# A change to a kernel

A Trainium2 kernel in raw Bass. Each change is traced through the code before it is run; then its result is given, and at the end why.

## The inputs

From the reference program:

~~~python
kernel_name = 'mk_early_fusion_embed_d1_tok_img1024_r4_407cf3'
~~~

The reference program's inputs, by name, type and shape:

~~~text
x: float32 [8, 1, 256, 256]
x_txt: int32 [8, 128]
L0_tok_vector_field: float32 [256, 256, 2]
L0_tok_nabla_w: float32 [2, 1, 3, 3]
L0_tok_div_w: float32 [1, 2, 3, 3]
L0_txt_emb: float32 [8000, 256]
L0_txt_Wq: float32 [4, 256, 256]
L0_txt_Wk: float32 [4, 256, 256]
L0_txt_Wv: float32 [4, 256, 256]
L0_txt_Wc: float32 [4, 256, 256]
L0_txt_W1: float32 [4, 256, 1024]
L0_txt_b1: float32 [4, 1024]
L0_txt_W2: float32 [4, 1024, 256]
L0_txt_b2: float32 [4, 256]
L0_txt_g1: float32 [4, 256]
L0_txt_be1: float32 [4, 256]
L0_txt_g2: float32 [4, 256]
L0_txt_be2: float32 [4, 256]
L0_attn_sink_bias: float32 []
L0_attn_Wq: float32 [256, 256]
L0_attn_bq: float32 [256]
L0_attn_Wk: float32 [64, 256]
L0_attn_bk: float32 [64]
L0_attn_Wv: float32 [64, 256]
L0_attn_bv: float32 [64]
L0_attn_Wo: float32 [256, 256]
L0_attn_bo: float32 [256]
L0_ffn_W_fc: float32 [1024, 256]
L0_ffn_W_proj: float32 [256, 1024]
~~~

## The kernel

This version passes the check below. Parts that the changes do not touch are left out, as marked.

~~~python
from contextlib import ExitStack
import numpy as np
import concourse.bass as bass
from concourse import mybir
F32 = mybir.dt.float32
BF16 = mybir.dt.bfloat16
I32 = mybir.dt.int32
U32 = mybir.dt.uint32
ALU = mybir.AluOpType
ACT = mybir.ActivationFunctionType
AX = mybir.AxisListType
P = 128
B, IMG = 8, 256
D, KC = 256, 2
SEQ = 128
VOCAB = 8000
LAYERS, TH, TKD, M = 4, 16, 16, 1024
MC = M // P
TOK = IMG + SEQ
TT = TOK // P
WIN, FH, FKV, HD = 64, 8, 2, 32
EPS = 1e-5
ITERS = 10
PAIRS = B // 2
RPP = IMG // 64
SLOTS = 2 * ITERS
HALF = 8
MASKED = -65536.0
STEPS, BETA, FIRES = 5, 0.9, 1.0
def spikes_of(y):
    mem, n = np.float32(0), 0
    for _ in range(STEPS):
        reset = np.float32(mem > np.float32(FIRES))
        mem = np.float32(np.float32(np.float32(BETA) * mem) + y) - reset * np.float32(FIRES)
        n += int(mem > np.float32(FIRES))
    return n
def least_drive(n):
    lo, hi = np.float32(0.0).view(np.int32), np.float32(8.0).view(np.int32)
    while hi - lo > 1:
        mid = np.int32((int(lo) + int(hi)) // 2)
        lo, hi = (lo, mid) if spikes_of(mid.view(np.float32)) >= n else (mid, hi)
    return float(hi.view(np.float32))
LEVELS = [least_drive(n) for n in range(1, STEPS + 1)]
POS = [0, 1, 4, 5, 2, 3, 6, 7]
SCALE_T = float(TKD) ** -0.5
SCALE_F = float(HD) ** -0.5
ORDER = [("A", 0), ("A", 1), ("F", 0), ("A", 2), ("F", 1), ("A", 3), ("F", 2), ("F", 3)]
SLOTS_IN = {"A": 3, "F": 2}
def build(nc, d, out):
    with ExitStack() as ctx:
        def sb(name, shape, dt=F32):
            return ctx.enter_context(nc.sbuf_tensor(name, shape, dt))
        def ps(name, shape, dt=F32):
            return ctx.enter_context(nc.psum_tensor(name, shape, dt))
        def sem(name):
            return ctx.enter_context(nc.semaphore(name))
        filtered = nc.dram_tensor("filtered", (2, B, IMG, IMG), F32, kind="Internal").ap()
        ident = sb("ident", [P, P])
        ident_h = sb("ident_h", [P, P], BF16)
        up_shift = sb("up_shift", [P, P])
        down_shift = sb("down_shift", [P, P])
        edge = sb("edge", [1, P])
        ones = sb("ones", [P, 4 * P])
        mask = sb("mask", [P, 2, 4, P], BF16)
        head_mask = sb("head_mask", [P, HALF])
        ones_pad = sb("ones_pad", [P, 2, 2 * TKD])
        pow_half = sb("pow_half", [P, 4])
        row_mask = sb("row_mask", [P, 4])
        pair_mask = sb("pair_mask", [P, 2])
        bq_m = sb("bq_m", [P, KC, 2])
        eps_c = sb("eps_c", [P, 4])
        pe = sb("pe", [P, D])
        taps = sb("taps", [P, 36])
        taps_std = sb("taps_std", [P, 36])
        taps_diff = sb("taps_diff", [P, 36])
        general_f = sb("general_f", [P, 1])
        general = sb("general", [P, 1], I32)
        tokens = sb("tokens", [P, B], I32)
        tok_f = sb("tok_f", [P, B])
        tok_neg = sb("tok_neg", [P, B])
        tok_idx = sb("tok_idx", [P, B], U32)
        h = sb("h", [P, B, D])
        w_attn = sb("w_attn", [P, KC, 4 * D])
        w1 = sb("w1", [P, KC, M])
        w2 = sb("w2", [P, MC, D])
        vecs = sb("vecs", [P, 5, D])
        b1 = sb("b1", [P, MC])
        hT = sb("hT", [P, KC, D])
        qT = sb("qT", [P, KC, D])
        km_all = sb("km", [P, KC * 2 * HALF * P])
        km = km_all[:].rearrange("p (g t h k) -> p g t h k", g=KC, t=2, h=HALF)
        v = sb("v", [P, 2, TH, 2 * TKD])
        prob = sb("prob", [P, 2, HALF, P])
        probT = sb("probT", [P, HALF, P])
        neg_max = sb("neg_max", [P, TT, HALF])
        rden = sb("rden", [P, 2, KC, P])
        attnT = sb("attnT", [P, KC, D])
        hidT = sb("hidT", [P, MC, D])
        stats = sb("stats", [P, TT, 6])
        mv = sb("mv", [P, TT, 2])
        var_eps = sb("var_eps", [P, TT])
        rstd = sb("rstd", [P, TT])
        o_all = sb("o_all", [P, PAIRS, RPP, IMG])
        vf = sb("vf", [P, 2, RPP, IMG])
        vq = sb("vq", [P, 2, RPP, IMG])
        u = sb("u", [P, RPP, IMG + 1])
        f3 = sb("f3", [P, 3, RPP, IMG])
        fa, fb, q_st = f3[:, 0], f3[:, 1], f3[:, 2]
        p1 = sb("p1", [P, RPP, IMG])
# ... lines 110 to 122 left out
        x = sb("x", [P, 2, TT, D])
        km_as = lambda k: km_all[:, k * TT * D:(k + 1) * TT * D]
        xn = km_as(0).rearrange("p (t n) -> p t n", t=TT)
        attn_f = km_as(1).rearrange("p (t n) -> p t n", t=TT)
# ... lines 127 to 142 left out
        def ringed(t):
            return t[:, 0:4 * (IMG + 2)].rearrange("p (r c) -> p r c", r=4)
# ... lines 145 to 154 left out
        ps_s = [ps(f"ps_s{i}", [P, HALF, P]) for i in range(2)]
# ... lines 156 to 158 left out
        quad = [s_flat[0][:, 0:512], s_flat[0][:, 512:1024], s_flat[1][:, 0:512], s_flat[1][:, 512:1024]]
# ... lines 160 to 182 left out
        def _(sp):
# ... lines 184 to 186 left out
            sp.dma_start(pe[:], d["pe"]).then_inc(s["l_tok"], 16)
            sp.dma_start(w_attn[:], d["w_attn"][0]).then_inc(s["l_attn"], 16)
            load_images = lambda k: sp.dma_start(o_all[:, k], d["o"][2 * k:2 * k + 2].rearrange("b (p r) c -> (b p) r c", r=RPP))
            load_images(0).then_inc(s["l_img"], 16)
# ... lines 191 to 209 left out
                def ring_rows(t, done):
                    sp.dma_start(t[1:P, 0], t[0:P - 1, 2]).then_inc(done, 16)
                    sp.dma_start(t[0:P - 1, 3], t[1:P, 1]).then_inc(done, 16)
# ... lines 213 to 224 left out
            def store_pair(l):
                sp.wait_ge(s["act_img"], l + 1)
                dst = filtered[0].rearrange("(a b) (p r) c -> a (b p) r c", b=2, r=RPP)
                dst = dst[l] if isinstance(l, int) else dst[bass.ds(l, 1)].rearrange("a p r c -> p (a r) c")
                sp.dma_start(dst, f_out[:]).then_inc(s["st_img"], 16)
            with sp.Fori(0, LAYERS - 1) as l:
                sp.wait_ge(s["pe_wc"], 4 * l + 4)
                sp.dma_start(w_attn[:], d["w_attn"][bass.ds(l + 1, 1)].rearrange("a p c n -> p (a c) n")).then_inc(s["l_attn"], 16)
                sp.wait_ge(s["pe_ff1"], 16 * l + 16)
                sp.dma_start(w1[:], d["w1"][bass.ds(l + 1, 1)].rearrange("a p c n -> p (a c) n")).then_inc(s["l_w1"], 16)
# ... lines 235 to 242 left out
            def load_x(b, j):
                src = filtered[bass.ds(which, 1), bass.ds(b, 1)].rearrange("w b (t p) c -> p (w b t) c", p=P)
                sp.dma_start(x[:, j, 0:2], src).then_inc(l_x[j], 16)
            sp.wait_ge(s["st_img"], 16 * (LAYERS - 1) + 16)
            for j in range(2):
                load_x(j, j)
            store_pair(LAYERS - 1)
            sp.wait_ge(s["st_img"], 16 * LAYERS + 16)
            def store(b, j):
                sp.wait_ge(s["f_out"], b + 3)
                sp.dma_start(out_v[bass.ds(b, 1)].rearrange("b p t n -> p (b t) n"), res[:, j]).then_inc(s["st_out"], 16)
# ... lines 254 to 262 left out
        N_CONST = 13 + 4
        N_CONST_ALL = N_CONST + 2 + 9 + 3
        @block.gpsimd
        def _(pool):
            c = 0
            def const(ins):
                nonlocal c
                ins.then_inc(s["c_pool"], 1)
                c += 1
                pool.wait_ge(s["c_pool"], c)
# ... lines 273 to 286 left out
            for b in range(B):
                rows = pool.indirect_dma_start(h[:, b, :], None, d["emb"], bass.IndirectOffsetOnAxis(ap=tok_idx[:, b:b + 1], axis=0))
                rows.then_inc(s["g_emb_first" if b < 2 else "g_emb"], 16)
                if b == 1:
                    const(pool.memset(v[:], 0.0))
                    const(pool.memset(ones_pad[:], 0.0))
                    for o in range(2):
                        const(pool.memset(ones_pad[:, o, TKD * o:TKD * o + TKD], 1.0))
                    assert c == N_CONST
            pool.wait_ge(s["g_emb_first"], 32)
            pool.wait_ge(s["g_emb"], 16 * (B - 2))
            const(pool.memset(mask[:], 0.0))
            const(pool.tensor_copy(ident_h[:], ident[:]))
            for first in range(2):
                for half in range(2):
                    m = mask[64 * half:64 * half + 64, first]
                    const(pool.affine_select(out=m, in_=m, compare_op=ALU.is_gt, fill=MASKED, base=0, pattern=[[0, 4], [1, P]], channel_multiplier=-1))
                    const(pool.affine_select(out=m, in_=m, compare_op=ALU.is_ge, fill=MASKED, base=WIN, pattern=[[0, 4], [-1, P]], channel_multiplier=1))
                    if first and half == 0:
                        const(pool.affine_select(out=m, in_=m, compare_op=ALU.is_ge, fill=MASKED, base=-WIN, pattern=[[0, 4], [1, P]], channel_multiplier=0))
            const(pool.memset(v_f[:, :, :, HD:], 1.0))
            for t in (xnT[:, :, 0:WIN], kT_f[:, :, 0:WIN]):
                const(pool.memset(t, 0.0))
            assert c == N_CONST_ALL
            with pool.Fori(0, 2 * LAYERS * PAIRS) as n:
                pool.wait_ge(s["dve_stat"], n + 1)
                pool.tensor_tensor(var_eps[:, 0:2], mv[:, 0:2, 1], eps_c[:, 0:2], ALU.add).then_inc(s["pool_eps"], 1)
                pool.wait_ge(s["pool_eps"], n + 1)
                pool.tensor_tensor(rstd[:, 0:2], var_eps[:, 0:2], pow_half[:, 0:2], ALU.pow).then_inc(s["pool_rstd"], 1)
            with pool.Fori(0, 2 * B) as n:
                pool.wait_ge(s["f_stat"], n + 1)
                pool.tensor_tensor(var_eps[:], mv[:, :, 1], eps_c[:, 0:TT], ALU.add).then_inc(s["f_eps"], 1)
                pool.wait_ge(s["f_eps"], n + 1)
                pool.tensor_tensor(rstd[:], var_eps[:], pow_half[:, 0:TT], ALU.pow).then_inc(s["f_rstd"], 1)
        @block.tensor
        def _(pe_):
            mm, tr = pe_.matmul, pe_.transpose
            def filter_slot(l, k):
                if k % 2 == 0:
                    pe_.wait_ge(s["act_tanh"], ITERS * l + k // 2 + 1)
                    mm(halo[:, 0], up_shift[:], u[:, 0, 0:IMG], start=True, stop=False)
                    mm(halo[:, 0], edge[:], ones[0:1, 0:IMG], start=False, stop=True).then_inc(s["pe_halo"], 1)
                else:
                    pe_.wait_ge(s["dve_flux"], ITERS * l + k // 2 + 1)
                    mm(halo[:, 1], down_shift[:], p1[:, RPP - 1], start=True, stop=True).then_inc(s["pe_halo"], 1)
            def turn_h(l, place, bank):
                what, i = ORDER[place]
                pe_.wait_ge(s["h_ready"] if what == "A" else s["dve_ln1"], 4 * l + i + 1)
                for t in range(2):
                    for c in range(KC):
                        last = tr(bank[:, D * c + P * t:D * c + P * t + P], h[:, 2 * i + t, P * c:P * c + P], ident[:])
                last.then_inc(s["pe_hT"], 1)
            def scores(l, i, n):
                t, g = n // 2, n % 2
                if n == 0:
                    pe_.wait_ge(s["act_q"], 4 * l + i + 1)
                if n < 2:
                    pe_.wait_ge(s["act_k"], 8 * l + 2 * i + g + 1)
                for half in range(2):
                    last = mm(ps_s[g][:, 4 * half:4 * half + 4].rearrange("p h k -> p (h k)"), qT[:, g, P * t:P * t + P],
                              km[:, g, t, 4 * half:4 * half + 4].rearrange("p h k -> p (h k)"), start=True, stop=True)
                last.then_inc(s["pe_s"], 1)
            def turn_probs(l, i, n, done):
                pe_.wait_ge(s["act_exp"], 16 * l + 4 * i + n + 1)
                if n == 0:
                    pe_.wait_ge(s["dve_ff2"], 4 * l + done + 1)
                    pe_.wait_ge(s["dve_wc"], 4 * l + i + 1)
                for hh in range(HALF):
                    last = tr(t_heads[:, hh], prob[:, n % 2, hh], ident[:])
                last.then_inc(s["pe_pT"], 1)
            def attend(l, i, n):
                t, g = n // 2, n % 2
                pe_.wait_ge(s["act_pT"], 16 * l + 4 * i + n + 1)
                if n == 0:
                    pe_.wait_ge(s["act_v"], 4 * l + i + 1)
                for den in range(2):
                    for o in range(2):
                        for j in range(4):
                            hh = 2 * j + o
                            w = ones_pad[:, o] if den else v[:, t, HALF * g + hh]
                            last = mm(sums[t][32 * j:32 * j + 32, D * den + P * g:D * den + P * g + P], w, probT[:, hh],
                                      start=(o == 0), stop=(o == 1), skip_group_check=True)
                if g == 1:
                    last.then_inc(s["pe_o"], 1)
            def project(dst, w, m):
                for c in range(KC):
                    last = mm(dst, w_attn[:, c, D * w + P * m:D * w + P * m + P], hT[:, c], start=(c == 0), stop=(c == KC - 1))
                return last
            def ff1(l, i, ms):
                for m in ms:
                    for c in range(KC):
                        last = mm(quad[(m // 2 + 1) % 4][:, D * (m % 2):D * (m % 2) + D], w1[:, c, P * m:P * m + P], hT[:, c], start=(c == 0), stop=(c == KC - 1))
                    if m % 2:
                        last.then_inc(s["pe_ff1"], 1)
            def head(l, place):
                what, i = ORDER[place]
                pe_.wait_ge(s["act_hT"], 8 * l + place + 1)
                if what == "A":
                    if i == 0:
                        pe_.wait_ge(s["l_attn"], 16 * l + 16)
                    project(quad[2][:, 0:D], 1, 0).then_inc(s["pe_k"], 1)
                    project(quad[1][:, 0:D], 0, 0)
                    project(quad[1][:, D:2 * D], 0, 1).then_inc(s["pe_q"], 1)
                else:
                    if i == 0:
                        pe_.wait_ge(s["l_w1"], 16 * l + 16)
                    ff1(l, i, range(4))
            def part_a(l, i, place, done, slot, after_f):
                if place == 0 or after_f:
                    head(l, place)
                if place == 0 or after_f:
                    filter_slot(l, slot)
                project(quad[3][:, 0:D], 1, 1).then_inc(s["pe_k"], 1)
                for t in range(2):
                    for c in range(KC):
                        last = mm(ps_m[:, D * t:D * t + D], hT[:, c, P * t:P * t + P], w_attn[:, c, 2 * D:3 * D], start=(c == 0), stop=(c == KC - 1))
                last.then_inc(s["pe_v"], 1)
                scores(l, i, 0)
                scores(l, i, 1)
                filter_slot(l, slot + 1)
                turn_probs(l, i, 0, done)
                scores(l, i, 2)
                attend(l, i, 0)
                turn_probs(l, i, 1, done)
                scores(l, i, 3)
                attend(l, i, 1)
                filter_slot(l, slot + 2)
                turn_probs(l, i, 2, done)
                attend(l, i, 2)
                turn_probs(l, i, 3, done)
                turn_h(l, place + 1, quad[3])
                attend(l, i, 3)
                filter_slot(l, slot + 3)
                head(l, place + 1)
                pe_.wait_ge(s["dve_attn"], 8 * l + 2 * i + 2)
                for t in range(2):
                    for c in range(KC):
                        last = mm(ps_t[:, 1, D * t:D * t + D], attnT[:, c, P * t:P * t + P], w_attn[:, c, 3 * D:4 * D], start=(c == 0), stop=(c == KC - 1))
                last.then_inc(s["pe_wc"], 1)
            def part_f(l, i, place, slot, after_f):
                if after_f:
                    filter_slot(l, slot)
                    turn_h(l, place, ps_m)
                    head(l, place)
                ff1(l, i, range(4, MC))
                filter_slot(l, slot + 1)
                if place + 1 < len(ORDER) and ORDER[place + 1][0] == "A":
                    turn_h(l, place + 1, ps_m)
# ... lines 435 to 439 left out
                for t in range(2):
                    mm(ps_t[:, 0, D * t:D * t + D], ones[0:1, 0:P], vecs[0:1, 2], start=True, stop=False)
                    for m in range(MC):
                        if t == 0 and m % 2 == 0:
                            pe_.wait_ge(s["act_ff1"], 16 * l + 4 * i + m // 2 + 1)
                        last = mm(ps_t[:, 0, D * t:D * t + D], hidT[:, m, P * t:P * t + P], w2[:, m], start=False, stop=(m == MC - 1))
                last.then_inc(s["pe_ff2"], 1)
            pe_.wait_ge(s["c_pool"], N_CONST)
            with pe_.Fori(0, LAYERS) as l:
                turn_h(l, 0, ps_m)
                slot = done = 0
                for place, (what, i) in enumerate(ORDER):
                    after_f = place > 0 and ORDER[place - 1][0] == "F"
                    if what == "A":
                        part_a(l, i, place, done, slot, after_f)
                    else:
                        part_f(l, i, place, slot, after_f)
                        done += 1
# ... lines 458 to 475 left out
            def tile_turn(n, t):
                pe_.wait_ge(s["f_exp_4"], TT * n + t + 1)
                if t == 0:
                    pe_.wait_ge(s["f_v"], n + 1)
                for hh in range(FH):
                    if hh == 4:
                        pe_.wait_ge(s["f_exp"], TT * n + t + 1)
                    last = tr(t_heads[:, hh], prob[:, t % 2, hh], ident[:])
                    if hh == 3:
                        last.then_inc(s["f_pT_ps_4"], 1)
                last.then_inc(s["f_pT_ps"], 1)
            def tile_attend(n, t):
                pe_.wait_ge(s["f_pT"], TT * n + t + 1)
                if t:
                    pe_.wait_ge(s["f_attn"], TT * n + t)
                for hh in range(FH):
                    for half in range(2):
                        at = 33 * POS[hh]
                        last = mm(ps_m[WIN * half:WIN * half + WIN, at:at + 33], probT[:, hh, WIN * half:WIN * half + WIN],
                                  v_f[:, 2 * t + half, POS[hh] // 4], start=True, stop=True)
                last.then_inc(s["f_o"], 1)
            def turn_rows(n, src, made, done):
                pe_.wait_ge(made, n + 1)
                for c in range(KC):
                    for t in range(TT):
                        last = tr(quad[2 + c][:, P * t:P * t + P], src[:, t, P * c:P * c + P], ident[:])
                last.then_inc(done, 1)
            def turn_x(n):
                turn_rows(n, xn, s["f_xn"], s["f_xnT_ps"])
            def turn_x2(n, j):
                turn_rows(n, xn2[:, j], s["f_xn2"], s["f_xn2T_ps"])
# ... lines 507 to 573 left out
            def two_batches(g, last_two):
                for j in range(2):
                    fuse_a(2 * g + j, j)
                for j in range(2):
                    fuse_f(2 * g + j, j, last_two)
            turn_x(0)
            with pe_.Fori(0, B // 2 - 1) as g:
                two_batches(g, False)
            two_batches(B // 2 - 1, True)
        @block.scalar
        def _(act):
            A = act.activation
            pending = []
            def flush():
                while pending:
                    pending.pop(0)()
            def filter_slot(l, k):
                if k % 2 == 0:
                    return
                def later():
                    act.wait_ge(s["dve_div"], ITERS * l + k // 2 + 1)
                    if k < SLOTS - 1:
                        A(u[:, :, 0:IMG], fa, ACT.Tanh).then_inc(s["act_tanh"], 1)
                    else:
                        act.wait_ge(s["st_img"], 16 * l + 16)
                        A(f_out[:], fa, ACT.Copy, scale=2.0).then_inc(s["act_img"], 1)
                pending.append(later)
            def exps(l, i, n):
                act.wait_ge(s["dve_max"], 16 * l + 4 * i + n + 1)
                for hh in range(HALF):
                    last = A(prob[:, n % 2, hh], ps_s[n % 2][:, hh], ACT.Exp, scale=-1.0, bias=neg_max[:, n % 2, hh:hh + 1])
                last.then_inc(s["act_exp"], 1)
            def probs_out(l, i, n):
                act.wait_ge(s["pe_pT"], 16 * l + 4 * i + n + 1)
                A(probT[:].rearrange("p h k -> p (h k)"), t_flat, ACT.Copy).then_inc(s["act_pT"], 1)
            def h_out(l, place, bank):
                act.wait_ge(s["pe_hT"], 8 * l + place + 1)
                A(hT[:].rearrange("p c n -> p (c n)"), bank, ACT.Copy).then_inc(s["act_hT"], 1)
            def keys_out(l, i, g):
                act.wait_ge(s["pe_k"], 8 * l + 2 * i + g + 1)
                for hh in range(HALF):
                    last = A(km[:, g, :, hh], quad[2 + g][:, 0:D].rearrange("p (t k) -> p t k", t=2), ACT.Copy, scale=head_mask[:, hh:hh + 1])
                last.then_inc(s["act_k"], 1)
            def part_a(l, i, place, slot):
                n = 4 * l + i + 1
                keys_out(l, i, 0)
                act.wait_ge(s["pe_q"], n)
                A(qT[:].rearrange("p c n -> p (c n)"), quad[1], ACT.Copy, scale=-SCALE_T).then_inc(s["act_q"], 1)
                flush()
                keys_out(l, i, 1)
                act.wait_ge(s["pe_v"], n)
                for t in range(2):
                    src = ps_m[:, D * t:D * t + D].rearrange("p (j o k) -> p j o k", o=2, k=TKD)
                    dst = v[:, t].rearrange("p (j o) k -> p j o k", o=2)
                    for o in range(2):
                        last = A(dst[:, :, o, TKD * o:TKD * o + TKD], src[:, :, o], ACT.Copy)
                last.then_inc(s["act_v"], 1)
                filter_slot(l, slot)
                flush()
                exps(l, i, 0)
                exps(l, i, 1)
                probs_out(l, i, 0)
                probs_out(l, i, 1)
                filter_slot(l, slot + 1)
                flush()
                exps(l, i, 2)
                if slot % 2:
                    probs_out(l, i, 2)
                    exps(l, i, 3)
                else:
                    exps(l, i, 3)
                    probs_out(l, i, 2)
                probs_out(l, i, 3)
                h_out(l, place + 1, quad[3])
                filter_slot(l, slot + 2)
                flush()
            def part_f(l, i, place, slot):
                act.wait_ge(s["l_bc"], 16 * l + 16)
                for m in range(MC):
                    if m == 4:
                        flush()
                    if m % 2 == 0:
                        act.wait_ge(s["pe_ff1"], 16 * l + 4 * i + m // 2 + 1)
                    last = A(hidT[:, m], quad[(m // 2 + 1) % 4][:, D * (m % 2):D * (m % 2) + D], ACT.Relu, bias=b1[:, m:m + 1])
                    if m % 2:
                        last.then_inc(s["act_ff1"], 1)
                filter_slot(l, slot)
                flush()
                next_a = place + 1 < len(ORDER) and ORDER[place + 1][0] == "A"
                if next_a:
                    h_out(l, place + 1, ps_m[:])
                filter_slot(l, slot + 1)
                flush()
                if place + 1 < len(ORDER) and not next_a:
                    h_out(l, place + 1, ps_m[:])
            act.wait_ge(s["c_general"], 1)
            with act.If(act.value_load(general[0:1, 0:1], min_val=0, max_val=1) > 0):
                own = gen_u[:, 1:3, 1:IMG + 1]
                def sigmoid(src, count):
                    act.wait_ge(s["gen_u_done"], count)
                    A(own, src, ACT.Tanh).then_inc(s["gen_tanh"], 1)
                    act.wait_ge(s["gen_tanh"], count)
                    A(own, own, ACT.Copy, scale=0.5, bias=0.5).then_inc(s["gen_u_done"], 1)
                act.wait_ge(s["gen_zero"], 1)
                with act.Fori(0, B) as b:
# ... lines 679 to 687 left out
            act.wait_ge(s["c_scaled"], 1)
            with act.Fori(0, LAYERS) as l:
                h_out(l, 0, ps_m[:])
                A(u[:, :, 0:IMG], o_all[:, bass.ds(l, 1)].rearrange("p a r c -> p (a r) c"), ACT.Tanh).then_inc(s["act_tanh"], 1)
# ... lines 692 to 698 left out
            def tile_exps(n, t):
                act.wait_ge(s["f_max"], TT * n + t + 1)
                for hh in range(FH):
                    last = A(prob[:, t % 2, hh], ps_s[t % 2][:, hh], ACT.Exp, bias=neg_max[:, t, hh:hh + 1])
                    if hh == 3:
                        last.then_inc(s["f_exp_4"], 1)
                last.then_inc(s["f_exp"], 1)
                A(sink_e[:, t], neg_max[:, t], ACT.Exp, bias=sink[:]).then_inc(s["f_sink"], 1)
            def tile_probs(n, t):
                for half, made in enumerate((s["f_pT_ps_4"], s["f_pT_ps"])):
                    act.wait_ge(made, TT * n + t + 1)
                    last = A(probT[:, 4 * half:4 * half + 4].rearrange("p h k -> p (h k)"), ps_t[:, half], ACT.Copy)
                last.then_inc(s["f_pT"], 1)
            def halves(dst, src, n_sem, n, done):
                act.wait_ge(n_sem, n + 1)
                A(dst[0], src[0][:, 0:TOK], ACT.Copy)
                A(dst[1], src[1][:, 0:TOK], ACT.Copy).then_inc(done, 1)
            def x_out(n):
                halves([xnT[:, c, WIN:] for c in range(KC)], quad[2:4], s["f_xnT_ps"], n, s["f_xnT"])
            def x2_out(n):
                halves([xn2T[:, c] for c in range(KC)], quad[2:4], s["f_xn2T_ps"], n, s["f_xn2T"])
# ... lines 720 to 740 left out
            def fuse_f(n, j, last_two):
                for m in range(MC + j):
                    if m < MC:
                        act.wait_ge(s["f_h_ps"], MC * n + m + 1)
                        A(hid_f[:, m], quad[m % 4][:, 0:TOK], ACT.Relu).then_inc(s["f_relu"], 1)
                    if j and m:
                        act.wait_ge(s["f_relu"], MC * n + m)
                        A(hid_f[:, m - 1], hid_f[:, m - 1], ACT.Square).then_inc(s["f_sq"], 1)
                act.wait_ge(s["f_out"], n + 1)
                act.wait_ge(s["f_z_ps_2"], n + 1)
                A(y_in[:, j, 0:2 * D], t_flat[:, 0:2 * D], ACT.Copy).then_inc(s["f_z_2"], 1)
                if j == 0:
                    x2_out(n + 1)
                elif not last_two:
                    x_out(n + 1)
                act.wait_ge(s["f_z_ps"], n + 1)
                A(y_in[:, j, 2 * D:], t_flat[:, 2 * D:TT * D], ACT.Copy).then_inc(s["f_z"], 1)
            def two_batches(g, last_two):
                for j in range(2):
                    fuse_a(2 * g + j, j)
                for j in range(2):
                    fuse_f(2 * g + j, j, last_two)
# ... lines 763 to 768 left out
        def _(dve):
            chain = [0]
            def tick(ins):
                chain[0] += 1
                ins.then_inc(s["chain"], 1)
                return chain[0]
            def link(ins):
                dve.wait_ge(s["chain"], tick(ins))
            def restart():
                dve.wait_ge(s["chain"], chain[0])
                dve.sem_clear(s["chain"])
                chain[0] = 0
# ... lines 781 to 789 left out
            link(ts(tok_neg[:], tok_f[:], 0.0, float(VOCAB), ALU.is_lt, ALU.mult))
            tt(tok_idx[:], tok_f[:], tok_neg[:], ALU.add).then_inc(s["c_idx"], 1)
            link(dve.memset(taps_std[:], 0.0))
            for at, val in ((4, -1.0), (7, 1.0), (13, -1.0), (14, 1.0), (19, -1.0), (22, 1.0), (30, -1.0), (31, 1.0)):
# ... lines 794 to 800 left out
            with dve.If(dve.value_load(general[0:1, 0:1], min_val=0, max_val=1) > 0):
                def taps9(dst, src, at, more):
                    for k in range(9):
                        view = src[:, k // 3:k // 3 + 2, k % 3:k % 3 + IMG]
                        if k == 0 and not more:
                            link(ts(dst, view, taps[:, at:at + 1], None, ALU.mult))
                        else:
                            link(stt(dst, view, taps[:, at + k:at + k + 1], dst, ALU.mult, ALU.add))
                dve.sem_inc(s["gen_free"], 1)
                dve.sem_inc(s["gen_u_done"], 1)
                for t in (*gen_p, gen_u):
                    last = dve.memset(t, 0.0)
                    tick(last) if t is not gen_u else last.then_inc(s["gen_zero"], 1)
                dve.wait_ge(s["gen_zero"], 1)
                dve.wait_ge(s["gen_vf_in"], 32)
                restart()
                with dve.Fori(0, B) as b:
# ... lines 818 to 820 left out
                    with dve.Fori(0, ITERS) as it:
                        n = ITERS * b + it + 1
                        dve.wait_ge(s["gen_halo_u"], 32 * n)
                        for k in range(2):
                            taps9(gen_g[k], gen_u, 9 * k, False)
                            link(tt(gen_g[k], gen_g[k], gen_vf[k], ALU.mult))
                        link(tt(gen_g[0], gen_g[0], gen_g[1], ALU.add))
                        link(stt(gen_q, gen_g[0], -0.5, gen_q, ALU.mult, ALU.add))
                        link(ts(gen_q, gen_q, 0.0, None, ALU.max))
                        tick(tt(gen_p[0][:, 1:3, 1:IMG + 1], gen_q, gen_vf[0], ALU.mult))
                        tt(gen_p[1][:, 1:3, 1:IMG + 1], gen_q, gen_vf[1], ALU.mult).then_inc(s["gen_flux"], 1)
                        dve.wait_ge(s["gen_halo_p"], 64 * n)
                        taps9(gen_t, gen_p[0], 18, False)
                        taps9(gen_t, gen_p[1], 27, True)
                        tt(gen_w, gen_o, gen_t, ALU.subtract).then_inc(s["gen_div"], 1)
                        restart()
                    dve.wait_ge(s["gen_u_done"], (ITERS + 1) * (b + 1) + 1)
                    ts(gen_w, gen_w, 2.0, None, ALU.mult).then_inc(s["gen_out"], 1)
                    dve.wait_ge(s["gen_st"], 16 * b + 16)
                    dve.sem_inc(s["gen_free"], 1)
            dve.wait_ge(s["l_img"], 16 * 5)
            link(ts(vq[:], vf[:], 0.25, None, ALU.mult))
            dve.wait_ge(s["c_pool"], N_CONST)
            for hh in range(HALF):
                tick(dve.tensor_reduce(head_mask[:, hh:hh + 1], ident[:, TKD * hh:TKD * hh + TKD], AX.X, ALU.add))
            for r in range(4):
                tick(dve.tensor_reduce(row_mask[:, r:r + 1], ident[:, 32 * r:32 * r + 32], AX.X, ALU.add))
            dve.wait_ge(s["chain"], chain[0])
            link(tt(pair_mask[:], row_mask[:, 0:2], row_mask[:, 2:4], ALU.add))
            ts(pair_mask[:], pair_mask[:], SCALE_F, None, ALU.mult).then_inc(s["c_scaled"], 1)
            dve.wait_ge(s["c_scaled"], 1)
            pe_rows = pe[:].unsqueeze(1)
            dve.wait_ge(s["g_emb_first"], 32)
            tt(h[:, 0:2], h[:, 0:2], pe_rows.to_broadcast([P, 2, D]), ALU.add).then_inc(s["h_ready"], 1)
            dve.wait_ge(s["g_emb"], 16 * (B - 2))
            tt(h[:, 2:], h[:, 2:], pe_rows.to_broadcast([P, B - 2, D]), ALU.add).then_inc(s["h_ready"], 3)
            dve.wait_ge(s["h_ready"], 4)
            p0_done = [0]
            def flux(l, k, between=lambda: None):
                dve.wait_ge(s["pe_halo"], SLOTS * l + k + 1)
                tt(fa[:, 0:RPP - 1], u[:, 1:RPP, 0:IMG], u[:, 0:RPP - 1, 0:IMG], ALU.subtract)
                ta = tick(tt(fa[:, RPP - 1], halo[:, 0], u[:, RPP - 1, 0:IMG], ALU.subtract))
                tb = tick(tt(fb, u[:, :, 1:], u[:, :, 0:IMG], ALU.subtract))
                dve.wait_ge(s["chain"], ta)
                tick(tt(fa, fa, vq[:, 0], ALU.mult))
                dve.wait_ge(s["chain"], tb)
                ta = chain[0]
                flux_b = tick(tt(fb, fb, vq[:, 1], ALU.mult))
                between()
                dve.wait_ge(s["chain"], ta)
# ... lines 871 to 873 left out
                stt(p1[:], q_st, 0.0, vf[:, 0], ALU.max, ALU.mult).then_inc(s["dve_flux"], 1)
                p0_done[0] = tick(stt(p0[:, :, 1:], q_st, 0.0, vf[:, 1], ALU.max, ALU.mult))
                dve.wait_ge(s["dve_flux"], ITERS * l + k // 2 + 1)
            def divergence(l, k):
                tick(tt(fa[:, 1:RPP], p1[:, 1:RPP], p1[:, 0:RPP - 1], ALU.subtract))
                dve.wait_ge(s["chain"], p0_done[0])
                tick(tt(fb, p0[:, :, 1:], p0[:, :, 0:IMG], ALU.subtract))
                dve.wait_ge(s["pe_halo"], SLOTS * l + k + 1)
                link(tt(fa[:, 0], p1[:, 0], halo[:, 1], ALU.subtract))
                link(tt(fa, fa, fb, ALU.add))
                tt(fa, o_all[:, bass.ds(l, 1)].rearrange("p a r c -> p (a r) c"), fa, ALU.subtract).then_inc(s["dve_div"], 1)
            def filter_slot(l, k, between=lambda: None):
                if k % 2 == 0:
                    flux(l, k, between)
                else:
                    divergence(l, k)
                    between()
            def head_max(l, i, n):
                dve.wait_ge(s["pe_s"], 16 * l + 4 * i + n + 1)
                dve.tensor_reduce(neg_max[:, n % 2], ps_s[n % 2][:], AX.X, ALU.min).then_inc(s["dve_max"], 1)
            def normalise(l, i, t):
                dve.wait_ge(s["pe_o"], 8 * l + 2 * i + t + 1)
                nums, dens = (sums[t][:, D * k:D * k + D].rearrange("p (c n) -> p c n", c=KC) for k in range(2))
                link(dve.reciprocal(rden[:, t], dens))
                tt(attnT[:, :, P * t:P * t + P], nums, rden[:, t], ALU.mult).then_inc(s["dve_attn"], 1)
            def moments(src, n, done):
                for t in range(n):
                    tick(dve.bn_stats(stats[:, t], src[:, t]))
                dve.wait_ge(s["chain"], chain[0])
                for t in range(n):
                    last = dve.bn_aggr(mv[:, t], stats[:, t])
                    tick(last) if t < n - 1 else last.then_inc(done, 1)
            def text_residual(n, i, ps_in, freed):
                hp = h[:, 2 * i:2 * i + 2]
                tt(hp, ps_in.rearrange("p (t n) -> p t n", t=2), hp, ALU.add).then_inc(freed, 1)
                dve.wait_ge(freed, n + 1)
                return hp
            def norm_start(l, what, i, order):
                n = 4 * l + i + 1
                if what == "A":
                    dve.wait_ge(s["pe_wc"], n)
                    hp = text_residual(n, i, ps_t[:, 1], s["dve_wc"])
                else:
                    dve.wait_ge(s["pe_ff2"], n)
                    dve.wait_ge(s["dve_ln1"], n)
                    hp = text_residual(n, i, ps_t[:, 0], s["dve_ff2"])
                moments(hp, 2, s["dve_stat"])
                def norm_end():
                    dve.wait_ge(s["dve_stat"], 8 * l + order)
                    dve.wait_ge(s["pool_rstd"], 8 * l + order)
                    gain, bias, done = (0, 1, s["dve_ln1"]) if what == "A" else (3, 4, s["h_ready"])
                    dve.wait_ge(s["l_vec"], 16 * l + 16)
                    scaled = [tick(stt(hp[:, t], hp[:, t], mv[:, t, 0:1], vecs[:, gain], ALU.subtract, ALU.mult)) for t in range(2)]
                    for t in range(2):
                        dve.wait_ge(s["chain"], scaled[t])
                        last = stt(hp[:, t], hp[:, t], rstd[:, t:t + 1], vecs[:, bias], ALU.mult, ALU.add)
                        tick(last) if t == 0 else last.then_inc(done, 1)
                return norm_end
            restart()
            with dve.Fori(0, LAYERS) as l:
                link(dve.memset(q_st, 0.0))
                slot = 0
                norm_end = None
                for place, (what, i) in enumerate(ORDER):
# ... lines 938 to 967 left out
            def order_of(g, j, which):
                return 4 * g + {("x", 0): 1, ("x", 1): 2, ("res", 0): 3, ("res", 1): 4}[which, j]
            def joined_norm(n, src, dst, count, done):
                moments(src, TT, s["f_stat"])
                dve.wait_ge(s["f_stat"], count)
                dve.wait_ge(s["f_rstd"], count)
                for t in range(TT):
                    last = ts(dst[:, t], src[:, t], mv[:, t, 0:1], rstd[:, t:t + 1], ALU.subtract, ALU.mult)
                    tick(last) if t < TT - 1 else last.then_inc(done, 1)
            def tile_max(n, t):
                dve.wait_ge(s["f_s"], TT * n + t + 1)
                link(dve.tensor_reduce(rmax[:, t % 2], ps_s[t % 2][:], AX.X, ALU.max))
                ts(neg_max[:, t], rmax[:, t % 2], sink[:], -1.0, ALU.max, ALU.mult).then_inc(s["f_max"], 1)
            def tile_normalise(n, t):
                dve.wait_ge(s["f_o"], TT * n + t + 1)
                dve.wait_ge(s["f_sink"], TT * n + t + 1)
                o = ps_m[:, 0:33 * FH].rearrange("p (h k) -> p h k", h=FH)
                in_order = sink_e[:, t].rearrange("p (b c r) -> p c b r", b=2, c=FKV)
                link(tt(den[:].rearrange("p (c b r) -> p c b r", b=2, c=FKV), o[:, :, HD:].rearrange("p (c b r) k -> p c b (r k)", b=2, c=FKV), in_order, ALU.add))
                link(dve.reciprocal(rden_f[:], den[:]))
                tt(attn_f[:, t].rearrange("p (h k) -> p h k", h=FH), o[:, :, 0:HD], rden_f[:].unsqueeze(2).to_broadcast([P, FH, HD]), ALU.mult).then_inc(s["f_attn"], 1)
            def prepare(g, n, j):
                dve.wait_ge(l_x[j], 16 * g + 16)
                ts(x[:, j, 2], h[:, bass.ds(n, 1)].rearrange("p a n -> p (a n)"), 1.0, None, ALU.mult).then_inc(s["f_xt"], 1)
                dve.wait_ge(s["f_xt"], n + 1)
                joined_norm(n, x[:, j], xn, order_of(g, j, "x"), s["f_xn"])
            def fuse_a(g, n, j):
                tile_max(n, 0)
                dve.wait_ge(s["f_v_ps"], n + 1)
                tt(v_f[:, :, :, 0:HD], ps_t[:, 0, 0:64 * 2 * TT].rearrange("p (w j k) -> p w j k", w=2 * TT, j=FKV),
                   bv_f[:].rearrange("p (j k) -> p j k", j=FKV).unsqueeze(1).to_broadcast([P, 2 * TT, FKV, HD]), ALU.add).then_inc(s["f_v"], 1)
                tile_max(n, 1)
                tile_max(n, 2)
# ... lines 1001 to 1008 left out
                rj = res[:, j]
                tt(rj, t_flat[:, 0:TT * D].rearrange("p (t n) -> p t n", t=TT), x[:, j], ALU.add).then_inc(s["f_y"], 1)
                dve.wait_ge(s["f_y"], n + 2)
                link(tt(rj, rj, bo_f[:].unsqueeze(1).to_broadcast([P, TT, D]), ALU.add))
                joined_norm(n, rj, xn2[:, j], order_of(g, j, "res"), s["f_xn2"])
            def squares(n):
                for m in range(MC):
                    dve.wait_ge(s["f_relu"], MC * n + m + 1)
                    tt(hid_f[:, m], hid_f[:, m], hid_f[:, m], ALU.mult).then_inc(s["f_sq"], 1)
            def spike_steps(n, j, cols, done):
                y, spk = y_in[:, j, cols], spikes[:, cols]
                rj = res[:, j].rearrange("p t n -> p (t n)")[:, cols]
                link(ts(spk, y, LEVELS[0], None, ALU.is_ge))
                for level in LEVELS[1:]:
                    link(stt(spk, y, level, spk, ALU.is_ge, ALU.add))
                last = stt(rj, spk, 1.0 / STEPS, rj, ALU.mult, ALU.add)
                last.then_inc(s["f_out"], 1) if done else tick(last)
            def count_spikes(n, j):
                dve.wait_ge(s["f_out"], n + 2)
                if j == 0:
                    dve.wait_ge(s["f_z"], n + 2)
                    spike_steps(n, j, slice(0, TT * D), True)
                else:
                    dve.wait_ge(s["f_z_2"], n + 1)
                    spike_steps(n, j, slice(0, 2 * D), False)
                    dve.wait_ge(s["f_z"], n + 2)
                    spike_steps(n, j, slice(2 * D, TT * D), True)
            def two_batches(g, last_two):
                for j in range(2):
                    fuse_a(g, 2 * g + j, j)
                squares(2 * g)
                if not last_two:
                    prepare(g + 1, 2 * g + 2, 0)
                for j in range(2):
                    count_spikes(2 * g + j, j)
                restart()
# ... lines 1045 to 1048 left out
            restart()
            with dve.Fori(0, B // 2 - 1) as g:
                two_batches(g, False)
            two_batches(B // 2 - 1, True)
def kernel(**inputs):
    import numpy as np
    import concourse.bacc as _bacc
    from concourse import mybir as _mybir
    from concourse.bass_utils import run_bass_kernel_spmd as _run
    I = {k: np.asarray(v) for k, v in inputs.items()}
    def chunks(w):
        return np.ascontiguousarray(np.swapaxes(w.reshape(*w.shape[:-2], -1, P, w.shape[-1]), -3, -2))
    t = {n: I["L0_txt_" + n] for n in ("Wq", "Wk", "Wv", "Wc", "W1", "b1", "W2", "b2", "g1", "be1", "g2", "be2")}
    a = {n: I["L0_attn_" + n] for n in ("Wq", "bq", "Wk", "bk", "Wv", "bv", "Wo", "bo")}
    pos = np.arange(SEQ, dtype=np.float32)[:, None]
    div = np.exp(np.arange(0, D, 2, dtype=np.float32) * np.float32(-np.log(np.float32(10000.0)) / np.float32(D)))
    pe = np.zeros((SEQ, D), np.float32)
    pe[:, 0::2], pe[:, 1::2] = np.sin(pos * div), np.cos(pos * div)
    wk4 = np.stack([np.concatenate([a["Wk"][HD * j:HD * j + HD]] * 4, 0) for j in range(FKV)], 0).reshape(FKV * P, D).T
    arrays = {
        "o": I["x"].reshape(B, IMG, IMG),
        "tokens": I["x_txt"].T,
        "vf": np.transpose(I["L0_tok_vector_field"], (2, 0, 1))[::-1],
        "nabla_w": I["L0_tok_nabla_w"].reshape(18),
        "div_w": I["L0_tok_div_w"].reshape(18),
        "pe": pe,
        "emb": I["L0_txt_emb"],
        "w_attn": chunks(np.concatenate([t["Wq"], t["Wk"], t["Wv"], t["Wc"]], -1)),
        "w1": chunks(t["W1"]),
        "w2": chunks(t["W2"]),
        "vecs": np.stack([t["g1"], t["be1"], t["b2"], t["g2"], t["be2"]], 1),
        "b1": np.transpose(t["b1"].reshape(LAYERS, MC, P), (0, 2, 1)),
        "wq_f": chunks(a["Wq"].T),
        "wk_f": chunks(wk4).reshape(P, KC, FKV, P),
        "wv_f": chunks(a["Wv"].T),
        "wo_f": chunks(a["Wo"].T),
        "w_fc": chunks(I["L0_ffn_W_fc"].T),
        "w_pr": chunks(I["L0_ffn_W_proj"].T),
        "bq_f": a["bq"].reshape(KC, P).T,
        "bk_f": np.tile(a["bk"].reshape(FKV, HD), (1, 4)).T,
        "bv_f": a["bv"],
        "bo_f": a["bo"],
        "sink": I["L0_attn_sink_bias"].reshape(1),
    }
    nc = _bacc.Bacc("TRN2", target_bir_lowering=False, num_devices=1)
    feeds, d = {}, {}
    for name, arr in arrays.items():
        arr = np.ascontiguousarray(arr)
        feeds["in_" + name] = arr
        d[name] = nc.dram_tensor("in_" + name, arr.shape, _mybir.dt.from_np(arr.dtype), kind="ExternalInput").ap()
    out = nc.dram_tensor("out", (B, TOK, D), F32, kind="ExternalOutput").ap()
# ... lines 1100 to 1103 left out
~~~

## The check

Each version is built for the chip and then run in the instruction-level simulator with its race detector on. The run must end, and the outputs must be finite and agree with the reference within bounds. A version can fail by a data race, a semaphore race, a deadlock, NaN or inf, wrong values, a read of memory that it has not written, or a refusal by the build. The simulator fills memory that was never written with NaN and refuses most reads of bytes that still belong to an earlier tile.

## Change 1, to the kernel above

~~~diff
--- before.py
+++ after.py
@@ -62,7 +62,7 @@
         edge = sb("edge", [1, P])
         ones = sb("ones", [P, 4 * P])
         mask = sb("mask", [P, 2, 4, P], BF16)
-        head_mask = sb("head_mask", [P, HALF])
+        head_mask = sb("head_mask", [P, 2])
         ones_pad = sb("ones_pad", [P, 2, 2 * TKD])
         pow_half = sb("pow_half", [P, 4])
         row_mask = sb("row_mask", [P, 4])
@@ -87,8 +87,8 @@
         b1 = sb("b1", [P, MC])
         hT = sb("hT", [P, KC, D])
         qT = sb("qT", [P, KC, D])
-        km_all = sb("km", [P, KC * 2 * HALF * P])
-        km = km_all[:].rearrange("p (g t h k) -> p g t h k", g=KC, t=2, h=HALF)
+        km_all = sb("km", [P, 4 * TT * D])
+        km = km_all[:, 0:KC * 2 * 2 * P].rearrange("p (g t o k) -> p g t o k", g=KC, t=2, o=2)
         v = sb("v", [P, 2, TH, 2 * TKD])
         prob = sb("prob", [P, 2, HALF, P])
         probT = sb("probT", [P, HALF, P])
@@ -336,15 +336,19 @@
                     for c in range(KC):
                         last = tr(bank[:, D * c + P * t:D * c + P * t + P], h[:, 2 * i + t, P * c:P * c + P], ident[:])
                 last.then_inc(s["pe_hT"], 1)
-            def scores(l, i, n):
-                t, g = n // 2, n % 2
-                if n == 0:
+            def scores(l, i, t):
+                if t == 0:
                     pe_.wait_ge(s["act_q"], 4 * l + i + 1)
-                if n < 2:
-                    pe_.wait_ge(s["act_k"], 8 * l + 2 * i + g + 1)
-                for half in range(2):
-                    last = mm(ps_s[g][:, 4 * half:4 * half + 4].rearrange("p h k -> p (h k)"), qT[:, g, P * t:P * t + P],
-                              km[:, g, t, 4 * half:4 * half + 4].rearrange("p h k -> p (h k)"), start=True, stop=True)
+                else:
+                    pe_.wait_ge(s["act_exp"], 16 * l + 4 * i + 2)
+                for g in range(KC):
+                    if t == 0:
+                        pe_.wait_ge(s["act_k"], 8 * l + 2 * i + g + 1)
+                    for j in range(4):
+                        rows = slice(32 * j, 32 * j + 32)
+                        at = 4 * (j % 2) + 2 * g
+                        last = mm(ps_s[j // 2][:, at:at + 2].rearrange("p h k -> p (h k)"), qT[rows, g, P * t:P * t + P],
+                                  km[rows, g, t].rearrange("p o k -> p (o k)"), start=True, stop=True, skip_group_check=True)
                 last.then_inc(s["pe_s"], 1)
             def turn_probs(l, i, n, done):
                 pe_.wait_ge(s["act_exp"], 16 * l + 4 * i + n + 1)
@@ -402,13 +406,11 @@
                         last = mm(ps_m[:, D * t:D * t + D], hT[:, c, P * t:P * t + P], w_attn[:, c, 2 * D:3 * D], start=(c == 0), stop=(c == KC - 1))
                 last.then_inc(s["pe_v"], 1)
                 scores(l, i, 0)
-                scores(l, i, 1)
                 filter_slot(l, slot + 1)
                 turn_probs(l, i, 0, done)
-                scores(l, i, 2)
+                scores(l, i, 1)
                 attend(l, i, 0)
                 turn_probs(l, i, 1, done)
-                scores(l, i, 3)
                 attend(l, i, 1)
                 filter_slot(l, slot + 2)
                 turn_probs(l, i, 2, done)
@@ -611,8 +613,8 @@
                 A(hT[:].rearrange("p c n -> p (c n)"), bank, ACT.Copy).then_inc(s["act_hT"], 1)
             def keys_out(l, i, g):
                 act.wait_ge(s["pe_k"], 8 * l + 2 * i + g + 1)
-                for hh in range(HALF):
-                    last = A(km[:, g, :, hh], quad[2 + g][:, 0:D].rearrange("p (t k) -> p t k", t=2), ACT.Copy, scale=head_mask[:, hh:hh + 1])
+                for o in range(2):
+                    last = A(km[:, g, :, o], quad[2 + g][:, 0:D].rearrange("p (t k) -> p t k", t=2), ACT.Copy, scale=head_mask[:, o:o + 1])
                 last.then_inc(s["act_k"], 1)
             def part_a(l, i, place, slot):
                 n = 4 * l + i + 1
@@ -633,16 +635,12 @@
                 exps(l, i, 0)
                 exps(l, i, 1)
                 probs_out(l, i, 0)
+                exps(l, i, 2)
                 probs_out(l, i, 1)
                 filter_slot(l, slot + 1)
                 flush()
-                exps(l, i, 2)
-                if slot % 2:
-                    probs_out(l, i, 2)
-                    exps(l, i, 3)
-                else:
-                    exps(l, i, 3)
-                    probs_out(l, i, 2)
+                exps(l, i, 3)
+                probs_out(l, i, 2)
                 probs_out(l, i, 3)
                 h_out(l, place + 1, quad[3])
                 filter_slot(l, slot + 2)
@@ -841,8 +839,7 @@
             dve.wait_ge(s["l_img"], 16 * 5)
             link(ts(vq[:], vf[:], 0.25, None, ALU.mult))
             dve.wait_ge(s["c_pool"], N_CONST)
-            for hh in range(HALF):
-                tick(dve.tensor_reduce(head_mask[:, hh:hh + 1], ident[:, TKD * hh:TKD * hh + TKD], AX.X, ALU.add))
+            tick(dve.tensor_reduce(head_mask[:], ident[:].rearrange("p (j o d) -> p o j d", o=2, d=TKD), AX.XY, ALU.add))
             for r in range(4):
                 tick(dve.tensor_reduce(row_mask[:, r:r + 1], ident[:, 32 * r:32 * r + 32], AX.X, ALU.add))
             dve.wait_ge(s["chain"], chain[0])
@@ -889,7 +886,7 @@
                     divergence(l, k)
                     between()
             def head_max(l, i, n):
-                dve.wait_ge(s["pe_s"], 16 * l + 4 * i + n + 1)
+                dve.wait_ge(s["pe_s"], 8 * l + 2 * i + n // 2 + 1)
                 dve.tensor_reduce(neg_max[:, n % 2], ps_s[n % 2][:], AX.X, ALU.min).then_inc(s["dve_max"], 1)
             def normalise(l, i, t):
                 dve.wait_ge(s["pe_o"], 8 * l + 2 * i + t + 1)
@@ -1064,6 +1061,8 @@
     div = np.exp(np.arange(0, D, 2, dtype=np.float32) * np.float32(-np.log(np.float32(10000.0)) / np.float32(D)))
     pe = np.zeros((SEQ, D), np.float32)
     pe[:, 0::2], pe[:, 1::2] = np.sin(pos * div), np.cos(pos * div)
+    order = [8 * (j // 2) + 4 * (j % 2) + 2 * g + o for g in range(KC) for j in range(4) for o in range(2)]
+    by_rows = lambda w: w.reshape(LAYERS, D, TH, TKD)[:, :, order].reshape(LAYERS, D, D)
     wk4 = np.stack([np.concatenate([a["Wk"][HD * j:HD * j + HD]] * 4, 0) for j in range(FKV)], 0).reshape(FKV * P, D).T
     arrays = {
         "o": I["x"].reshape(B, IMG, IMG),
@@ -1073,7 +1072,7 @@
         "div_w": I["L0_tok_div_w"].reshape(18),
         "pe": pe,
         "emb": I["L0_txt_emb"],
-        "w_attn": chunks(np.concatenate([t["Wq"], t["Wk"], t["Wv"], t["Wc"]], -1)),
+        "w_attn": chunks(np.concatenate([by_rows(t["Wq"]), by_rows(t["Wk"]), t["Wv"], t["Wc"]], -1)),
         "w1": chunks(t["W1"]),
         "w2": chunks(t["W2"]),
         "vecs": np.stack([t["g1"], t["be1"], t["b2"], t["g2"], t["be2"]], 1),
~~~

### Trace

1. The diff, in order.
 - `head_mask` shrinks from [P, 8] to [P, 2].
 - `km_all` goes from 4096 to 4*3*256 = 3072 fp32. `km` becomes a view (g, t, o, k) of its first 2*2*2*128 = 1024 columns.
 - `scores` now takes t and issues eight 32-row matmuls into both `ps_s` tensors. It waits `act_q` and `act_k` (t=0) or `act_exp` (t=1), and increments `pe_s` once per t.
 - PE `part_a` calls `scores` twice instead of four times.
 - `keys_out` makes two masked copies per g instead of eight.
 - ACT `part_a` moves `exps(2)` before `probs_out(1)`, and fixes `exps(3)` before `probs_out(2)`.
 - `head_mask` comes from one XY reduce.
 - `head_max` waits on a new `pe_s` count.
 - The host permutes the head columns of Wq and Wk.

2. Head numbering. Column 128g + 32j + 16o of the permuted Wq/Wk holds head 8(j//2) + 4(j%2) + 2g + o. The matmul for (g, j) writes `ps_s[j // 2]`, heads at..at+1, with at = 4(j%2) + 2g. For g=1, j=3 this is `ps_s[1]` entries 6, 7, original heads 14, 15. `attend` reads `v[:, t, HALF * g + hh]` with g = n%2, so entry 6 of tensor 1 pairs with head 14. For g=0, j=0 it is heads 0, 1 in `ps_s[0]`. The numbering agrees.

3. Mask. Does the XY reduce give the parity of a 16-row group? Row p of `ident` has its one at column p = 32j + 16o + d, and the view is (p, o, j, d), reduced over j and d. Row 20 gives [0, 1]; row 96 gives [1, 0]. In `keys_out`, `km[:, g, :, o]` keeps the rows of parity o. With K = 32 rows, row group j contributes only head o of that pair. The output is [P, 2], as declared, and its write is followed by `dve.wait_ge(s["chain"], chain[0])` and then `c_scaled`, which ACT waits on. Closed.

4. Space. `km_all` loses 4 KiB per partition and `head_mask` loses 24 bytes. `km_as(0)` and `km_as(1)` need 768 columns each, within 3072. Further uses are in lines left out; the size allows k up to 3.

5. Row tiles and banks. Do two row tiles share a PSUM bank, which the Trainium skill's PSUM page calls a collision? `ps_s[i]` is 8*128 fp32 = 4 KiB, two banks. j=0 writes columns 0:512 of tensor 0 (`quad[0]`), j=1 `quad[1]`, j=2 `quad[2]`, j=3 `quad[3]`. Each j keeps its own bank for both g. Within a bank, g=0 takes columns 0:256 and g=1 takes 256:512. Each is a complete single-matmul group, so the second start clears bits but no data. Start partitions 0/32/64/96 of `qT` and `km` match. Legal.

6. What was in those banks before? At l=0, i=0 the PE issues:
 - `project(quad[2][:, 0:D], 1, 0)`, raising `pe_k` to 1;
 - `project(quad[1]...)` twice, raising `pe_q` to 1;
 - `project(quad[3][:, 0:D], 1, 1)`, raising `pe_k` to 2;
 - the V projection into `ps_m`, raising `pe_v` to 1;
 - then `scores(0, 0, 0)`.
 
 ACT runs `keys_out(0)` (reads `quad[2]`, `act_k` = 1), the `qT` copy (reads `quad[1]`, `act_q` = 1), `flush()`, then `keys_out(1)`, which reads `quad[3][:, 0:D]` twice and raises `act_k` to 2.

7. Does the new `scores` wait for that last read before it writes `quad[3]`? At t=0 it waits `act_q` >= 1. Then g=0 waits `act_k` >= 8*0 + 2*0 + 0 + 1 = 1. Under that wait alone it issues j = 0, 1, 2, 3. For j=3, g=0: `ps_s[3 // 2]` is `ps_s[1]`, at = 4, entries 4:6, flat columns 512:768. `quad[3]` is `s_flat[1][:, 512:1024]`, so these are exactly `quad[3][:, 0:256]`, the key projection of g=1. The wait `act_k` >= 2 is reached only when g becomes 1, after that matmul.

8. Could another wait cover it? The V projection waits on nothing from ACT. At place 0, `filter_slot(l, slot)` waits `act_tanh`, which ACT raises before `keys_out(0)`; in later parts the pending Tanh is flushed before `keys_out(1)`. `act_q` is raised before `keys_out(1)` in ACT's queue. `act_exp` is waited only at t=1. In the removed code, g=0 wrote only `ps_s[0]` (quads 0 and 1), and everything in `ps_s[1]` came after `act_k` >= 2; the split by j lost that. So the PE write and ACT's two `keys_out(1)` reads are unordered. Nor does the other direction order them: `keys_out(1)` waits only `pe_k` >= 2, which the projection raised.

9. The same holds on a middle trip, l=1, i=2: g=0 waits `act_k` >= 8 + 4 + 1 = 13, while `keys_out(1)` raises it to 14. On the last, l=3, i=3: 31 against 32. Every A part has the hole. Because ACT still has the `qT` copy's successor work to do, the PE can well overwrite the keys of g=1 before they are copied; both engines in one bank and quadrant is also the collision that the PSUM page describes.

10. Banks 0 to 2 at g=0: `quad[1]` is covered by `act_q`, and `quad[2]` by `act_k` >= 1. `quad[0]` holds nothing of this projection.

11. The second round. `scores(l, i, 1)` waits `act_exp` >= 16l + 4i + 2, so both exp passes have read `ps_s`. `head_max` for n=0, 1 waits `pe_s` >= 8l+2i+1, and for n=2, 3 waits +2; two increments per A part times four make 8 per layer. `neg_max[:, 0]` is rewritten only after `pe_s` +2, which follows `act_exp` +2. Ordered.

12. The reordered ACT. `exps(2)` rewrites `prob[:, 0]` after `probs_out(0)` has waited `pe_pT` +1, so the transposes have read it. `exps(3)` rewrites `prob[:, 1]` after `probs_out(1)` waited +2. Deadlock question: `exps(2)` needs `pe_s` +2, and PE reaches `scores(1)` after `turn_probs(0)` and `act_exp` +2, both supplied earlier. `attend(0)` needs `act_pT` +1, also earlier. The DVE's place order for `head_max` is in lines left out, so its interleaving with the filter slots cannot be closed here.

13. Weighing. The sole fault established is the g=0, j=3 matmul into `quad[3][:, 0:256]` with only `act_k` +1 behind it, against `keys_out(1)`. It is present from the first A part on every schedule as a missing order. Wrong keys might follow, but the race detector should report the unordered access first. The forecast is a data race in PSUM.

Verdict before the run: it fails with a data race (chance of passing: 4 in 100).

### Result

The version failed with a data race.

~~~text
PsumBankConflict: PSUM bank conflict (core 0): Activation READ(ps_s1) and the earlier PE WRITE(ps_s1) both use PSUM bank 4, partitions 0-31, and nothing orders them: the earlier instruction is PE instruction #22 and engine Activation is only synchronized with PE instructions through #14.
Prior Instruction I-443 :  PE Matmult out=[dt.float32@ps_s1_set+512:[[1024, 128], [1, 256]]] in=[dt.float32@km_set+294912:[[3072, 32], [1, 256]], dt.float32@qT_set+49152:[[512, 32], [1, 128]]] start_tensor_calc=True stop_tensor_calc=True tile_size=(32, 128) tile_position=(96, 0) 
Current Instruction I-2469 : ACT Activation wait:S[pe_k]>=R[Activation_tmp_2466] out=[dt.float32@km_set+512:[[3072, 128], [256, 2], [1, 128]]] in=[dt.float32@ps_s1_set+512:[[1024, 128], [1, 256]], 0, dt.float32@head_mask_set:[[2, 128], [1, 1]], 0] func=ActivationFunctionType.Copy 
~~~

## Trying a fix

Step 7 found it: I-443 is the g=0, j=3 matmul (`tile_position=(96, 0)`) into `ps_s1_set+512`, `quad[3][:, 0:256]`; I-2469 is the `keys_out` copy for g=1, o=0. `scores` must wait for both key copies before its first matmul.

~~~diff
--- before.py
+++ after.py
@@ -340,9 +340,8 @@
                 if t == 0:
                     pe_.wait_ge(s["act_q"], 4 * l + i + 1)
+                    pe_.wait_ge(s["act_k"], 8 * l + 2 * i + 2)
                 else:
                     pe_.wait_ge(s["act_exp"], 16 * l + 4 * i + 2)
                 for g in range(KC):
-                    if t == 0:
-                        pe_.wait_ge(s["act_k"], 8 * l + 2 * i + g + 1)
                     for j in range(4):
                         rows = slice(32 * j, 32 * j + 32)
~~~

At t=0 the count 8l+2i+2 puts both `keys_out` calls before any score write, so `quad[3]` is free. No wait cycle is added: `pe_s` already rose only after g=1 had waited for this count, and both key projections precede `scores`. The t=1 round still has `act_exp`. The remaining risk is the reordered ACT queue against the DVE order in left-out lines, or a hidden fault in the 32-row matmuls; a pass is likely. Chance of passing: 87 in 100.

The patched version passed the check.

The pass confirms that the `act_k` order removes the conflict and that the reordered ACT queue gets through this check; the patched version was not run on a chip. It cures the fault. "`scores` must wait for both key copies before its first matmul" is too strong: at g=0 only j=3 needs the second copy. The patch also orders j=0, 1, 2 of g=0 after `keys_out(l, i, 1)`, which they do not need.

## Why change 1 failed

The rule comes from the Trainium skill's PSUM page: accesses by two engines to one bank and quadrant need an order. Before the change the g=1 wait stood ahead of every score write to `ps_s[1]`, so it guarded the bank as well as the operand. A chip could be harmed too, since the keys can be overwritten before the copy, and a colliding read mostly gets wrong data.

The trace in hindsight. The forecast was right, and step 7 decided it.

Step 8 says "`act_exp` is waited only at t=1"; `turn_probs` waits on it too, though for this part it comes after `scores(l, i, 0)`, so the finding holds. The same step's "in later parts the pending Tanh is flushed before `keys_out(1)`" rests partly on slot bookkeeping that is left out.

The counts 13 against 14 and 31 against 32 in step 9 recount correctly. Step 12 left the DVE place order open; the patched version keeps the reordered ACT code and passes, which settles that doubt for the check. No second fault showed.

To carry over. When a change redistributes matmul outputs over PSUM banks, recheck for each first write which earlier tenant of that bank and quadrant may still be being read by another engine, and whether the wait ahead of the write counts that read, not only the operand's readiness.
